# Deeper prefetch for the final paired gather: two index halves per slot in the last pass, split index and x loads on the sync queue, a separate pair-gather loop on Pool, and reordered Vector work in the norm stage

A Trainium2 kernel in raw Bass, reviewed for correctness before it was run.

## The reference

~~~python
import numpy as np
import jax
import jax.numpy as jnp
def _softmax(x, axis=-1):
    return jax.nn.softmax(x, axis=axis)
def _gelu(x):
    return jax.nn.gelu(x, approximate=True)
def _silu(x):
    return jax.nn.silu(x)
def _sigmoid(x):
    return jax.nn.sigmoid(x)
def _layernorm(x, axis=-1, eps=1e-05):
    m = jnp.mean(x, axis=axis, keepdims=True)
    v = jnp.var(x, axis=axis, keepdims=True)
    return (x - m) / jnp.sqrt(v + eps)
def _scatter_add(tgt, idx, src, axis=0):
    return tgt.at[idx].add(src)
def _segment_sum(src, seg, n):
    return jax.ops.segment_sum(src, seg, n)
kernel_name = 'mk_gnn_resnorm_d1_gnn_r32_f652a3'
def setup_inputs(seed: int=0):
    np.random.seed(seed)
    _w = jnp.asarray
    def _rec_inputs():
        import jax
        import jax.numpy as jnp
        _gk = jax.random.key(seed)
        x = -0.0005121 + 1.001 * jax.random.normal(jax.random.fold_in(_gk, 1), (50000, 64), jnp.float32)
        src = jax.random.randint(jax.random.fold_in(_gk, 2), (50000,), 0, 50000, jnp.int32)
        dst = jnp.minimum((50000 * jax.random.uniform(jax.random.fold_in(_gk, 3), (50000,)) ** 2.0).astype(jnp.int32), 49999)
        _o = jnp.argsort(dst, stable=True)
        src = src[_o]
        dst = dst[_o]
        return (x, src, dst)
    x, src, dst = _rec_inputs()
    def _L0_gnn_setup():
        import jax, jax.numpy as jnp
        import numpy as np
        N = 50000
        E = 25000
        D = 64
        L = 3
        def _edge_conv(x, src, dst, w1, bb1, w2, bb2):
            xi = x[dst]
            xj = x[src]
            m = jnp.concatenate([xi, xj - xi], axis=-1)
            h = jax.nn.relu(m @ w1 + bb1) @ w2 + bb2
            agg = jax.ops.segment_sum(h, dst, num_segments=N)
            cnt = jax.ops.segment_sum(jnp.ones((dst.shape[0],), h.dtype), dst, num_segments=N)
            return agg / jnp.maximum(cnt, 1.0)[:, None]
        key = jax.random.key(seed)
        k_x, k_e, k_w1, k_w2 = jax.random.split(key, 4)
        s = 0.05
        x = jax.random.normal(k_x, (N, D), jnp.float32)
        edge_index = jax.random.randint(k_e, (2, E), 0, N)
        W1 = jax.random.normal(k_w1, (L, 2 * D, 4 * D), jnp.float32) * s
        b1 = jnp.zeros((L, 4 * D), jnp.float32)
        W2 = jax.random.normal(k_w2, (L, 4 * D, D), jnp.float32) * s
        b2 = jnp.zeros((L, D), jnp.float32)
        return {'x': x, 'edge_index': edge_index, 'W1': W1, 'b1': b1, 'W2': W2, 'b2': b2}
    _L0_gnn_all = _L0_gnn_setup()
    _L0_gnn_in = {k: v for k, v in _L0_gnn_all.items() if k in ('W1', 'b1', 'W2', 'b2')}
    del _L0_gnn_all
    return {'x': x, 'src': src, 'dst': dst, 'L0_gnn_W1': _L0_gnn_in['W1'], 'L0_gnn_b1': _L0_gnn_in['b1'], 'L0_gnn_W2': _L0_gnn_in['W2'], 'L0_gnn_b2': _L0_gnn_in['b2']}
def reference(x, src, dst, L0_gnn_W1, L0_gnn_b1, L0_gnn_W2, L0_gnn_b2):
    import jax
    import jax.numpy as jnp
    def _L0_gnn_ref(x, edge_index, W1, b1, W2, b2):
        import jax, jax.numpy as jnp
        import numpy as np
        N = 50000
        E = 25000
        D = 64
        L = 3
        def _edge_conv(x, src, dst, w1, bb1, w2, bb2):
            xi = x[dst]
            xj = x[src]
            m = jnp.concatenate([xi, xj - xi], axis=-1)
            h = jax.nn.relu(m @ w1 + bb1) @ w2 + bb2
            agg = jax.ops.segment_sum(h, dst, num_segments=N)
            cnt = jax.ops.segment_sum(jnp.ones((dst.shape[0],), h.dtype), dst, num_segments=N)
            return agg / jnp.maximum(cnt, 1.0)[:, None]
        src = edge_index[0]
        dst = edge_index[1]
        for l in range(L):
            x = _edge_conv(x, src, dst, W1[l], b1[l], W2[l], b2[l])
            if l < L - 1:
                x = jax.nn.relu(x)
        return x
    edge_index = jnp.stack([src, dst])
    x = _layernorm(x + _L0_gnn_ref(x, edge_index, L0_gnn_W1, L0_gnn_b1, L0_gnn_W2, L0_gnn_b2), axis=-1)
    return x
_drawn_inputs = setup_inputs
def setup_inputs(seed=0):
    import zlib
    import numpy as np
    out = dict(_drawn_inputs(seed))
    spreads = {'L0_gnn_b1': (0.0, 0.1), 'L0_gnn_b2': (0.0, 0.1)}
    factors = {'L0_gnn_W1': 2.722}
    for name, (base, spread) in spreads.items():
        noise = np.random.default_rng([zlib.crc32(name.encode()), seed]).standard_normal(out[name].shape)
        drawn = base * np.exp(spread * noise) if base else spread * noise
        out[name] = jnp.asarray(drawn.astype(out[name].dtype))
    for name, factor in factors.items():
        out[name] = (out[name] * factor).astype(out[name].dtype)
    return out
~~~

## The kernel before

This version passed the check below.

Parts that the change does not touch are left out, as marked.

~~~python
from contextlib import ExitStack
import concourse.bass as bass
from concourse import mybir
F32 = mybir.dt.float32
BF16 = mybir.dt.bfloat16
I32 = mybir.dt.int32
I16 = mybir.dt.int16
U8 = mybir.dt.uint8
ALU = mybir.AluOpType
ACT = mybir.ActivationFunctionType
AX = mybir.AxisListType
P = 128
N = 50000
E = 50000
D = 64
HID = 256
HH = HID // P
L = 3
T = 4
G = T * P
NG = -(-max(N, E) // G)
R = NG * G
ZERO_ROW = R
W = D + 2
PITCH = 2 * D + 2
COUNT = D
SLOTS = 4
STEPS = NG // SLOTS
EPS = 1e-5
XT_SLOTS = 7
XT_ROUNDS = NG // XT_SLOTS
CHUNK = R // XT_ROUNDS
OH = 8
OH_ROUNDS = NG * T // OH
def uses(k):
    return -(-(NG - k) // SLOTS)
def program(nc, x, src, dst, dst_next, dst_prev, dst_line, dst_line_back, w1, b1, w2, b2, out):
    ctx = ExitStack()
    with ctx:
        def sb(name, shape, dt=F32):
            return ctx.enter_context(nc.sbuf_tensor(name, shape, dt))
        def ps(name, shape):
            return ctx.enter_context(nc.psum_tensor(name, shape, F32))
        def sem(name):
            return ctx.enter_context(nc.semaphore(name))
        def sems(name, n):
            return [sem(f"{name}{k}") for k in range(n)]
        node_table = nc.dram_tensor("node_table", [R, W], F32).ap()
        xi_rows = nc.dram_tensor("xi_rows", [R, D], F32).ap()
        edge_rows = [nc.dram_tensor(f"edge_rows{l}", [R + 1, D if l < L - 1 else 2 * D], F32).ap() for l in range(L)]
        goes_on = nc.dram_tensor("goes_on", [2, R], U8).ap()
        def by_group(table):
            return table[0:R, :].rearrange("(g p t) d -> g p (t d)", p=P, t=T)
        ident = sb("ident", [P, P])
# ... lines 55 to 104 left out
        inv = [sb(f"inv{k}", [P, 2, T]) for k in range(2)]
        total_of = [sb(f"total_of{k}", [P, T]) for k in range(SLOTS)]
        neg_mean = [sb(f"neg_mean{k}", [P, T]) for k in range(SLOTS)]
        var = [sb(f"var{k}", [P, 3, T]) for k in range(2)]
# ... lines 109 to 142 left out
        run_end_made = sem("run_end_made")
        idx_loaded = sems("idx_loaded", SLOTS)
        gathered = sems("gathered", SLOTS)
        near_loaded = sems("near_loaded", SLOTS)
        xi_stored = sems("xi_stored", SLOTS)
        turned = sem("turned")
        places_kept = sem("places_kept")
        feat_copied = sem("feat_copied")
        feat_filled = sem("feat_filled")
        hidden_made = sem("hidden_made")
        hidden_kept = sem("hidden_kept")
        value_made = sem("value_made")
        value_kept = sem("value_kept")
        summed = sem("summed")
        half_back = sem("half_back")
        back = sem("back")
        inv_step = sem("inv_step")
        rows_made = sem("rows_made")
        made_stored = sems("made_stored", SLOTS)
        behind_row_in = sem("behind_row_in")
        carried = sem("carried")
        behind_made = sem("behind_made")
        first_made = sem("first_made")
        pairs_added = sem("pairs_added")
        centred = sem("centred")
        cen_made = sem("cen_made")
        squared = sem("squared")
        root_made = sem("root_made")
        inv_made = sem("inv_made")
        passed = {e.engine: sem(name) for name, e in
                  (("passed_pool", nc.gpsimd), ("passed_sp", nc.sync), ("passed_dve", nc.vector), ("passed_pe", nc.tensor))}
        block = ctx.enter_context(nc.Block())
        def wait(eng, semaphore, value):
            if not isinstance(value, int) or value > 0:
                eng.wait_ge(semaphore, value)
        def exists(n):
            return not isinstance(n, int) or 0 <= n < NG
        def over_groups(eng, step, lag=0, first=1):
            for i in range(first):
                for k in range(SLOTS):
                    step(i, k)
            with eng.Fori(first, STEPS) as i:
                for k in range(SLOTS):
                    step(i, k)
            for n in range(STEPS * SLOTS, NG + lag):
                step(n // SLOTS, n % SLOTS)
        def wait_alone(eng, semaphore, value):
            wait(eng, semaphore, value)
            if not isinstance(value, int):
                eng.sem_inc(passed[eng.engine], 1)
        def slot_of(k, lag):
            return (k - lag) % SLOTS
        def slot_uses(i, k, lag):
            return i if k >= lag else i - 1
        assert SLOTS == 4
        def place_of(l, n):
            return NG - 1 - n if l == 1 else n
        def cols(n):
            return bass.ds(n * T, T)
        def edge_range(l, n):
            return (same_run_back if l == 1 else same_run)[:, bass.ds(n * G, G)]
        def along(l, ap):
            return ap[:, ::-1] if l == 1 else ap
        @block.sync
        def _(sp):
            sp.dma_start(dst_i[:, :], dst).then_inc(dst_in, 16)
            for a, ap in enumerate((dst_line, dst_line_back)):
                sp.dma_start(line[:, a, :], bass.AP(ap.tensor, 0, [[G, NG], [1, G + 1]])).then_inc(line_in, 16)
            sp.wait_ge(index_made, 1)
            sp.wait_ge(edges_in, 48)
            def first(i, k):
                n = i * SLOTS + k
                if exists(n):
                    wait(sp, xi_stored[k], 16 * i)
                    sp.dma_start(idx[k][:, :], dst_row[:, cols(n)]).then_inc(idx_loaded[k], 16)
                if exists(n - 2):
                    s = slot_of(k, 2)
                    sp.wait_ge(gathered[s], 16 * T * (slot_uses(i, k, 2) + 1))
                    if isinstance(n, int) and n - 2 + SLOTS >= NG:
                        sp.dma_start(idx[s][:, :], src_i[:, cols(s)]).then_inc(idx_loaded[s], 16)
                    sp.dma_start(by_group(xi_rows)[bass.ds(n - 2, 1), :, :].rearrange("a p (t d) -> p (a t) d", t=T),
                                 rows[s][:, :, 0:D]).then_inc(xi_stored[s], 16)
            over_groups(sp, first, lag=2)
            for l in range(L):
                near = by_group(xi_rows if l == 0 else edge_rows[l - 1])
                index = (src_i, end_of, start_of)[l]
                def load_index(i, k):
                    sp.dma_start(idx[k][:, :], index[:, cols(place_of(l, i * SLOTS + k))]).then_inc(idx_loaded[k], 16)
                def load_near(i, k):
                    sp.dma_start(rows[k][:, :, 0:D],
                                 near[bass.ds(place_of(l, i * SLOTS + k), 1), :, :].rearrange("a p (t d) -> p (a t) d", t=T))\
                        .then_inc(near_loaded[k], 16)
                if l == 0:
                    for k in range(SLOTS):
                        sp.wait_ge(xi_stored[k], 16 * uses(k))
                else:
                    if l == 1:
                        sp.wait_ge(places_kept, NG)
                    sp.wait_ge(turned, l * NG)
                    for k in range(SLOTS):
                        load_index(0, k)
                    for k in range(SLOTS):
                        sp.wait_ge(made_stored[k], 16 * uses(k) * l)
                for k in range(SLOTS):
                    load_near(0, k)
                if l == 1:
                    sp.dma_start(same_run[COUNT:COUNT + 1, G:R + G], same_run[COUNT + 1:COUNT + 2, G:R + G])\
                        .then_inc(behind_row_in, 16)
                def load(i, k):
                    if isinstance(i, int) and i == 0:
                        return
                    n = i * SLOTS + k
                    wait_alone(sp, turned, l * NG + n - SLOTS + 1)
                    if l == 0:
                        wait_alone(sp, places_kept, n - SLOTS + 1)
                    load_index(i, k)
                    load_near(i, k)
                over_groups(sp, load)
            def load_pair(i, k):
                n = i * SLOTS + k
                if isinstance(i, int) and i == 0:
                    sp.wait_ge(turned, L * NG)
                wait(sp, pairs_added, 2 * (n - SLOTS + 1))
                sp.dma_start(idx[k][:, 0:2], pair_row[:, bass.ds(n * 2, 2)]).then_inc(idx_loaded[k], 16)
                sp.dma_start(flat[k][:, T * D:2 * T * D], by_group(x)[bass.ds(n, 1), :, :].rearrange("a p n -> p (a n)"))\
                    .then_inc(near_loaded[k], 16)
            sp.wait_ge(facts_made, 3)
            over_groups(sp, load_pair)
            for k in range(SLOTS):
                sp.wait_ge(made_stored[k], 16 * uses(k) * (L + 1))
        @block.gpsimd
        def _(pool):
            pool.memset(w2_sb[:, :, :, :], 0.0)
            pool.memset(ident[:, :], 0.0)
            pool.memset(before[:, :], 1.0)
            pool.memset(eps[:, :], EPS)
            pool.memset(zeros16[:, :], 0.0)
            pool.iota(iota_lo[:, :], [[1, G]], base=0, channel_multiplier=0, allow_small_or_imprecise_dtypes=True)
            pool.iota(iota_hi[:, :], [[1, NG]], base=0, channel_multiplier=0, allow_small_or_imprecise_dtypes=True)
            pool.drain().then_inc(constants, 1)
            pool.affine_select(out=ident[:, :], in_=ident[:, :], compare_op=ALU.not_equal, fill=1.0,
                               base=0, pattern=[[-1, P]], channel_multiplier=1).then_inc(constants, 1)
            pool.affine_select(out=before[:, :], in_=before[:, :], compare_op=ALU.is_gt, fill=0.0,
                               base=0, pattern=[[1, NG]], channel_multiplier=-1).then_inc(constants, 1)
            def gather(table, turn, tiles, ready, places):
                last_row = pool.to_reg(table.shape[0] - 1)
                def step(i, k):
                    if isinstance(i, int) and i == 0:
                        ready(k)
                    wait_alone(pool, idx_loaded[k], 16 * (turn * uses(k) + i + 1))
                    for t in range(tiles):
                        pool.indirect_dma_start(
                            out=places(k, t), out_offset=None, in_=table,
                            in_offset=bass.IndirectOffsetOnAxis(ap=idx[k][:, t:t + 1], axis=0),
                            bounds_check=last_row).then_inc(gathered[k], 16)
                over_groups(pool, step)
            def nothing(k):
                pass
            def nodes_ready(k):
                if k == 0:
                    for j in range(XT_SLOTS):
                        pool.wait_ge(xt_stored[j], 16 * XT_ROUNDS)
            def edges_ready(l):
                def ready(k):
                    if k == 0:
                        pool.wait_ge(zero_row_in, 16 * L)
                        for j in range(SLOTS):
                            pool.wait_ge(made_stored[j], 16 * uses(j) * (l + 1))
                return ready
            def near_half(k, t):
                return rows[k][:, t, 0:D]
            def far_half(k, t):
                return rows[k][:, t, D:2 * D]
            def far_half_and_places(k, t):
                return rows[k][:, t, D:D + W]
            def pair(k, a):
                return flat[k][:, a * 2 * D:(a + 1) * 2 * D]
            gather(x, 0, T, nothing, near_half)
            gather(node_table, 1, T, nodes_ready, far_half_and_places)
            gather(edge_rows[0], 2, T, edges_ready(0), far_half)
            gather(edge_rows[1], 3, T, edges_ready(1), far_half)
            gather(edge_rows[2], 4, T // 2, edges_ready(2), pair)
        @block.tensor
        def _(pe):
            pe.wait_ge(constants, 1)
            pe.matmul(count_ps, zeros16[:, 0:NG], zeros16[:, :], start=True, stop=False)
            with pe.Fori(0, OH_ROUNDS) as i:
                for h in range(2):
                    pe.wait_ge(onehot_made, i * 2 + h + 1)
                    for t in range(OH // 2):
                        last = pe.matmul(count_ps, oh_hi[:, h, t, :], oh_lo[:, h, t, :], start=False, stop=False)
                    last.then_inc(onehot_used, 1)
            pe.matmul(count_ps, zeros16[:, 0:NG], zeros16[:, :], start=False, stop=True).then_inc(counted, 1)
            pe.wait_ge(constants, 3)
            pe.wait_ge(totals_made, 1)
            pe.matmul(prefix_ps, before[0:NG, :], total[:, :], start=True, stop=True).then_inc(prefixed, 1)
            for a, steps in enumerate((4, 5, 11, 11)):
                pe.wait_ge(upto_step, steps)
                for t in range(T):
                    last = pe.transpose(facts_ps[a][:, t, :], facts[:, a, t:G:T], ident[0:NG, 0:NG])
                last.then_inc(facts_turned, 1)
            pe.wait_ge(weights_made, 2)
            pe.wait_ge(weights_in, 16 * (2 + L + 2))
            for l in range(L):
                at = l * NG
                def stages(i, k):
                    n = i * SLOTS + k
                    if exists(n):
                        pe.wait_ge(gathered[k], 16 * T * ((l + 1) * uses(k) + i + 1))
                        pe.wait_ge(near_loaded[k], 16 * (l * uses(k) + i + 1))
                        wait(pe, feat_copied, at + n - 1)
                        if l:
                            wait(pe, feat_filled, at - NG + n - 1)
                        for t in range(T):
                            last = pe.transpose(feat_ps[k % 2][:, t:G:T], rows[k][:, t, 0:2 * D], ident[:, :])
                        last.then_inc(turned, 1)
                    def first_half_back():
                        if l == L - 1 and exists(n - 4):
                            wait(pe, rows_made, at + n - 4)
                            wait_alone(pe, summed, at + n - 3)
                            for t in range(T):
                                last = pe.transpose(back_ps[:, t, 0:D], sums[k % 2][0:D, 1 + t:G + 1:T], ident[0:D, 0:D])
                            last.then_inc(half_back, 1)
                    draining = isinstance(n, int) and n > NG - 1
                    if not draining:
                        first_half_back()
                    if exists(n - 1):
                        b = (k - 1) % 2
                        pe.wait_ge(feat_copied, at + n)
                        if l:
                            pe.wait_ge(feat_filled, at - NG + n)
                        wait(pe, hidden_kept, 2 * (at + n - 2))
                        for h in range(HH):
                            pe.matmul(hidden_ps[b][:, h, :], w1_sb[:, l, h * P:(h + 1) * P], feat[b][:, :],
                                      start=True, stop=True).then_inc(hidden_made, 1)
                    def sums_back():
                        if l < L - 1 and exists(n - 3):
                            wait(pe, rows_made, at + n - 3)
                            pe.wait_ge(summed, at + n - 2)
                            for t in range(T):
                                last = pe.transpose(back_ps[:, t, 0:D + 1], sums[(k - 3) % 2][0:D + 1, 1 + t:G + 1:T],
                                                    ident[0:D + 1, 0:D + 1])
                            last.then_inc(back, 1)
                        if l == L - 1 and exists(n - 4):
                            wait_alone(pe, half_back, n - 3)
                            wait_alone(pe, summed, at + n - 2)
# ... lines 389 to 391 left out
                    def second_product():
                        if exists(n - 2):
                            b = k % 2
                            width = D + 1 if l < L - 1 else D
                            pe.wait_ge(hidden_kept, 2 * (at + n - 1))
                            wait(pe, value_kept, at + n - 2)
                            for h in range(HH):
                                last = pe.matmul(value_ps[0:width, :], w2_sb[:, l, h, 0:width], hidden[b][:, h, :],
# ... lines 400 to 410 left out
        def _(act):
# ... lines 412 to 421 left out
            for l in range(L):
                act.dma_start(edge_rows[l][ZERO_ROW:ZERO_ROW + 1, :], zeros16[0:1, 0:2 * edge_rows[l].shape[1]].bitcast(F32))\
                    .then_inc(zero_row_in, 16)
            def table(i):
                for k in range(XT_SLOTS):
                    wait(act, xt_stored[k], 16 * i)
                    act.dma_start(xt[k][:, :, 0:D],
                                  by_group(x)[bass.ds(i * XT_SLOTS + k, 1), :, :].rearrange("a p (t d) -> p (a t) d", t=T))\
# ... lines 430 to 435 left out
                act.dma_start(same_run[0:D + 1, bass.ds(i * CHUNK, CHUNK)],
                              goes_on[0:1, bass.ds(i * CHUNK, CHUNK)].broadcast_to([D + 1, CHUNK])).then_inc(runs_in, 16)
                act.dma_start(same_run[D + 1:P, bass.ds(i * CHUNK + G, CHUNK)],
                              goes_on[0:1, bass.ds(i * CHUNK, CHUNK)].broadcast_to([P - D - 1, CHUNK])).then_inc(runs_in, 16)
                act.dma_start(same_run_back[:, bass.ds(i * CHUNK, CHUNK)],
                              goes_on[1:2, bass.ds(i * CHUNK, CHUNK)].broadcast_to([D + 1, CHUNK])).then_inc(runs_in, 16)
                if isinstance(i, int) and i == 0:
                    act.wait_ge(place_made, 2)
# ... lines 444 to 455 left out
            for l in range(L):
                at = l * NG
                def stages(i, k):
                    n = i * SLOTS + k
                    if exists(n):
                        wait(act, hidden_made, 2 * (at + n - 1))
                        act.wait_ge(turned, at + n + 1)
                        p0 = D if l else 0
                        act.activation(feat[k % 2][p0:P, :], feat_ps[k % 2][p0:P, :], ACT.Copy)\
                            .then_inc(feat_copied, 1)
                    if exists(n - 1):
                        b = (k - 1) % 2
                        wait(act, value_made, at + n - 2)
                        for h in range(HH):
                            act.wait_ge(hidden_made, 2 * (at + n - 1) + h + 1)
                            act.activation(hidden[b][:, h, :], hidden_ps[b][:, h, :], ACT.Relu,
                                           bias=b1_sb[:, l * HH + h:l * HH + h + 1]).then_inc(hidden_kept, 1)
                    def keep_value():
                        if exists(n - 2):
                            b = k % 2
                            width = D + 1 if l < L - 1 else D
                            wait(act, summed, at + n - 3)
                            act.wait_ge(value_made, at + n - 1)
                            act.activation(value[b][0:width, :], value_ps[0:width, :], ACT.Identity,
# ... lines 480 to 483 left out
                    if l == L - 1 and exists(n - 4):
                        wait(act, made_stored[k], 16 * (l * uses(k) + slot_uses(i, k, 4)))
                        act.wait_ge(back, at + n - 3)
                        act.activation(made[k][:, :], back_ps[:, :, :].rearrange("p t d -> p (t d)"), ACT.Copy)\
# ... lines 488 to 491 left out
                    if exists(n - lag):
                        s, width = slot_of(k, lag), edge_rows[l].shape[1]
                        act.wait_ge(rows_made, at + n - lag + 1)
                        act.dma_start(by_group(edge_rows[l])[bass.ds(place_of(l, n - lag), 1), :, :].rearrange("a p n -> p (a n)"),
                                      made[s][:, 0:T * width]).then_inc(made_stored[s], 16)
                over_groups(act, stages, lag=3 if l < L - 1 else 4)
            def norm(i, k):
                n = i * SLOTS + k
                if exists(n):
                    b = k % 2
                    wait(act, inv_made, n - 1)
                    act.wait_ge(centred, n + 1)
                    for t in range(T):
                        wait(act, squared, T * n + t)
                        act.activation(sq[:, :], res[k][:, t, :], ACT.Square, bias=neg_mean[k][:, t:t + 1],
                                       accum_out=var[b][:, 0, t:t + 1]).then_inc(squared, 1)
                    act.wait_ge(squared, T * (n + 1))
                    act.activation(var[b][:, 1, :], var[b][:, 0, :], ACT.Sqrt, bias=eps[:, :], scale=1.0 / D)\
# ... lines 510 to 517 left out
        def _(dve):
            dve.memset(b2_sb[D:D + 1, :], 1.0).then_inc(weights_made, 1)
            dve.wait_ge(dst_in, 16)
            dve.tensor_scalar(dst_row[:, :], dst_i[:, :], N - 1, None, ALU.min).then_inc(index_made, 1)
            dve.tensor_scalar(hi_i[:, :], dst_i[:, :], 9, None, ALU.logical_shift_right).then_inc(parts_cut, 1)
            dve.tensor_scalar(lo_i[:, :], dst_i[:, :], G - 1, None, ALU.bitwise_and).then_inc(parts_cut, 1)
            dve.wait_ge(parts_cut, 2)
            dve.tensor_copy(hi[:, :], hi_i[:, :]).then_inc(parts_made, 1)
# ... lines 526 to 535 left out
            def onehot(i):
                for h in range(2):
                    wait(dve, onehot_used, i * 2 + h - 1)
                    dve.tensor_tensor(oh_hi[:, h, :, :], iota_hi[:, :].unsqueeze(1).broadcast_to([P, q, NG]),
                                      hi[:, bass.ds(i * OH + h * q, q)].unsqueeze(2).broadcast_to([P, q, NG]),
# ... lines 541 to 552 left out
            dve.wait_ge(upto_step, 1)
            dve.tensor_scalar(upto[:, 1:G + 1], count_ps, upto[:, 0:1], None, ALU.add).then_inc(upto_step, 1)
            dve.wait_ge(upto_step, 2)
            dve.tensor_tensor(has[:, :], upto[:, 1:G + 1], upto[:, 0:G], ALU.is_gt).then_inc(upto_step, 1)
            dve.wait_ge(upto_step, 3)
            for a, (first, off) in enumerate(((1, -1.0), (0, 0.0))):
                dve.scalar_tensor_tensor(facts[:, a, :], upto[:, first:first + G], off - ZERO_ROW, has[:, :],
                                         ALU.add, ALU.mult).then_inc(upto_step, 1)
            for a in range(2):
                dve.wait_ge(facts_turned, a + 1)
                dve.tensor_scalar(place_t[:, a, :, :].rearrange("p h t -> p t h"), facts_ps[a], float(ZERO_ROW), None,
                                  ALU.add).then_inc(place_made, 1)
            dve.tensor_tensor(recip[:, :], upto[:, 1:G + 1], upto[:, 0:G], ALU.subtract).then_inc(upto_step, 1)
            dve.tensor_scalar(lone[:, :], has[:, 1:G:2], -1.0, 1.0, ALU.mult, ALU.add).then_inc(upto_step, 1)
            dve.wait_ge(upto_step, 7)
            dve.tensor_scalar(recip[:, :], recip[:, :], 1.0, None, ALU.max).then_inc(upto_step, 1)
            dve.tensor_tensor(facts[:, 3, 0:G:2], facts[:, 0, 0:G:2], lone[:, :], ALU.mult).then_inc(upto_step, 1)
            dve.wait_ge(upto_step, 9)
            dve.tensor_tensor(facts[:, 3, 0:G:2], facts[:, 3, 0:G:2], facts[:, 0, 1:G:2], ALU.add)
            dve.reciprocal(recip[:, :], recip[:, :]).then_inc(upto_step, 1)
            dve.wait_ge(upto_step, 10)
            dve.tensor_tensor(facts[:, 2, :], recip[:, :], has[:, :], ALU.mult).then_inc(facts_made, 1)
            dve.wait_ge(facts_made, 1)
            dve.tensor_tensor(facts[:, 3, 1:G:2], facts[:, 2, 0:G:2], has[:, 1:G:2], ALU.mult).then_inc(facts_made, 1)
            dve.wait_ge(facts_made, 2)
            dve.tensor_tensor(facts[:, 2, 0:G:2], facts[:, 2, 0:G:2], lone[:, :], ALU.mult).then_inc(upto_step, 1)
            dve.wait_ge(facts_turned, 4)
            dve.tensor_copy(own_scale.rearrange("p (h t) -> p t h", t=T), facts_ps[2])
            dve.tensor_copy(before_scale.rearrange("p (h t) -> p t h", t=2), facts_ps[3][:, 1:T:2, :])
            dve.tensor_scalar(pair_row.rearrange("p (h t) -> p t h", t=2), facts_ps[3][:, 0:T:2, :], float(ZERO_ROW), None,
                              ALU.add).then_inc(facts_made, 1)
            dve.wait_ge(weights_in, 16 * (2 + L + 2))
            dve.tensor_tensor(w1_sb[0:D, :, :], w1_sb[0:D, :, :], w1b_low[:, :, :], ALU.subtract).then_inc(weights_made, 1)
            dve.wait_ge(runs_in, 16 * 3 * XT_ROUNDS)
            dve.wait_ge(run_end_made, 2)
            for l in range(L):
                at = l * NG
                def stages(i, k):
                    n = i * SLOTS + k
                    if exists(n) and l == 0:
                        dve.wait_ge(gathered[k], 16 * T * (uses(k) + i + 1))
                        dve.tensor_copy(end_of[:, cols(n)], rows[k][:, :, 2 * D].bitcast(I32))
                        dve.tensor_copy(start_of[:, cols(n)], rows[k][:, :, 2 * D + 1].bitcast(I32)).then_inc(places_kept, 1)
                    if exists(n) and l:
                        wait(dve, hidden_made, 2 * (at + n - 1))
                        dve.wait_ge(turned, at + n + 1)
                        wait(dve, feat_filled, at - NG + n)
                        carry = 0.0 if isinstance(n, int) and n == 0 else along(l, feat[(k - 1) % 2][0:D, :])[:, G - 1:G]
                        dve.tensor_tensor_scan(along(l, feat[k % 2][0:D, :]), edge_range(l, n)[0:D, :],
                                               along(l, feat_ps[k % 2][0:D, :]), carry, ALU.mult, ALU.add)\
                            .then_inc(feat_filled, 1)
                    if l < L - 1 and exists(n - 3):
                        b, s = (k - 3) % 2, slot_of(k, 3)
                        m = n - 3
# ... lines 607 to 609 left out
                        wait_alone(dve, inv_step, 2 * (at + m) + 1)
                        dve.tensor_tensor(inv[b][:, 1, :], inv[b][:, 0, :], run_end[:, l, cols(g)], ALU.mult)\
                            .then_inc(inv_step, 1)
                        dve.wait_ge(inv_step, 2 * (at + m) + 2)
                        wait(dve, made_stored[s], 16 * (l * uses(s) + slot_uses(i, k, 3)))
                        dve.scalar_tensor_tensor(made[s][:, 0:T * D].rearrange("p (t d) -> p t d", t=T), back_ps[:, :, 0:D], 0.0,
                                                 inv[b][:, 1, :].unsqueeze(2).broadcast_to([P, T, D]), ALU.max, ALU.mult)\
                            .then_inc(rows_made, 1)
                    m = n - 2
                    b = k % 2
                    start = isinstance(m, int) and m == 0
                    if l < L - 1 and exists(m):
                        wait(dve, back, at + m - 1)
                        dve.wait_ge(value_kept, at + m + 1)
                        wait(dve, summed, at + m)
                        carry = 0.0 if start else along(l, sums[1 - b][0:D + 1, 1:G + 1])[:, G - 1:G]
                        dve.tensor_tensor_scan(along(l, sums[b][0:D + 1, 1:G + 1]), edge_range(l, m)[0:D + 1, :],
                                               along(l, value[b][0:D + 1, :]), carry, ALU.mult, ALU.add).then_inc(summed, 1)
                    if l == L - 1 and (exists(m) or (isinstance(m, int) and m == NG)):
                        last = isinstance(m, int) and m == NG
                        p0, p1 = (D if last else 0), (D if start else P)
                        dve.wait_ge(back, at + m - 1)
                        if not last:
                            dve.wait_ge(value_kept, at + m + 1)
                        dve.wait_ge(summed, at + m)
                        if not start:
                            dve.wait_ge(behind_made, m)
                        dve.tensor_tensor_scan(sums[b][p0:p1, 1:G + 1], same_run[p0:p1, bass.ds(m * G, G)], value[b][p0:p1, :],
                                               0.0 if start else sums[1 - b][p0:p1, G:G + 1], ALU.mult, ALU.add)\
                            .then_inc(summed, 1)
                        if start:
                            dve.memset(sums[b][0:D, 0:1], 0.0).then_inc(carried, 1)
                            dve.memset(sums[b][D:P, G:G + 1], 0.0).then_inc(carried, 1)
                        elif not last:
                            dve.tensor_copy(sums[b][0:D, 0:1], sums[1 - b][0:D, G:G + 1]).then_inc(carried, 1)
                        if not last:
                            dve.wait_ge(summed, at + m + 1)
                            dve.wait_ge(carried, m + 2)
                            dve.scalar_tensor_tensor(value[1 - b][D:P, :], same_run[0:D, bass.ds(m * G, G)], 0.0,
                                                     sums[b][0:D, 0:G], ALU.is_equal, ALU.mult).then_inc(behind_made, 1)
                if l == L - 1:
                    dve.wait_ge(behind_row_in, 16)
                over_groups(dve, stages, lag=3, first=2 if l == 0 else 1)
            def norm(i, k):
                n = i * SLOTS + k
                if exists(n - 1):
                    s = slot_of(k, 1)
                    dve.wait_ge(centred, n)
                    dve.tensor_tensor(cen[s][:, :, :], res[s][:, :, :],
                                      neg_mean[s][:, :].unsqueeze(2).broadcast_to([P, T, D]), ALU.add).then_inc(cen_made, 1)
                if exists(n):
                    dve.wait_ge(gathered[k], 16 * T * (L + 1) * uses(k) + 16 * (T // 2) * (i + 1))
                    dve.wait_ge(near_loaded[k], 16 * (L * uses(k) + i + 1))
                    xs = [flat[k][:, (T + t) * D:(T + t + 1) * D] for t in range(T)]
                    own = [flat[k][:, (t // 2) * 2 * D:(t // 2) * 2 * D + D] for t in range(T)]
                    ahead = [flat[k][:, (t // 2) * 2 * D + D:(t // 2 + 1) * 2 * D] for t in range(T)]
                    for t in (0, 2, 1, 3):
                        dve.scalar_tensor_tensor(res[k][:, t, :], own[t], own_scale[:, bass.ds(n * T + t, 1)], xs[t],
                                                 ALU.mult, ALU.add, accum_out=total_of[k][:, t:t + 1] if t % 2 else None)\
                            .then_inc(first_made, 1)
                if exists(n - 2):
                    b, s = k % 2, slot_of(k, 2)
                    dve.wait_ge(root_made, n - 1)
                    dve.reciprocal(var[b][:, 2, :], var[b][:, 1, :]).then_inc(inv_made, 1)
                if exists(n):
                    dve.wait_ge(first_made, T * n + 2)
                    for t in (0, 2):
                        dve.scalar_tensor_tensor(res[k][:, t, :], ahead[t], before_scale[:, bass.ds(n * 2 + t // 2, 1)],
                                                 res[k][:, t, :], ALU.mult, ALU.add, accum_out=total_of[k][:, t:t + 1])\
                            .then_inc(pairs_added, 1)
                if exists(n - 2):
                    dve.wait_ge(inv_made, n - 1)
                    dve.wait_ge(cen_made, n - 1)
                    dve.wait_ge(made_stored[s], 16 * (L * uses(s) + slot_uses(i, k, 2)))
                    dve.tensor_tensor(made[s][:, 0:T * D].rearrange("p (t d) -> p t d", t=T), cen[s][:, :, :],
                                      var[b][:, 2, :].unsqueeze(2).broadcast_to([P, T, D]), ALU.mult).then_inc(rows_made, 1)
                if exists(n):
                    dve.wait_ge(pairs_added, 2 * n + 2)
                    dve.wait_ge(first_made, T * (n + 1))
                    dve.tensor_scalar(neg_mean[k][:, :], total_of[k][:, :], -1.0 / D, None, ALU.mult)\
                        .then_inc(centred, 1)
            over_groups(dve, norm, lag=2)
def kernel(x, src, dst, L0_gnn_W1, L0_gnn_b1, L0_gnn_W2, L0_gnn_b2):
    import numpy as np
    import concourse.bacc as bacc
    from concourse.bass_utils import run_bass_kernel_spmd
    def pad(a, rows, fill):
        a = np.asarray(a)
        whole = np.full((rows,) + a.shape[1:], fill, a.dtype)
        whole[:a.shape[0]] = a
        return whole
    def by_tile(a):
        return np.ascontiguousarray(a.reshape(NG, P, T).transpose(1, 0, 2).reshape(P, NG * T))
    line = np.concatenate([np.full(1, -1, np.int32), pad(dst, R, N), np.full(1, N + 1, np.int32)])
    arrays = {
# ... lines 705 to 717 left out
    args = [nc.dram_tensor(name, a.shape, mybir.dt.from_np(a.dtype), kind="ExternalInput").ap()
            for name, a in arrays.items()]
    out = nc.dram_tensor("out_dram", (R, D), F32, kind="ExternalOutput").ap()
    program(nc, *args, out)
    result = run_bass_kernel_spmd(nc, [arrays], core_ids=[0])
    return result.results[0]["out_dram"][:N]
~~~

## The change

The last pass gathers two edge-row pairs per group, so it uses only two of the four columns in each `idx` slot. The change uses both column halves, which lets the sync queue load indices eight groups ahead while the x rows are loaded four groups behind them. Pool then has its indices on chip early and waits directly on `pairs_added` before refilling `flat`, instead of waiting for an index load that itself waited on `pairs_added`. On the Vector engine the first own-row product is moved ahead of the centring of the previous group.

~~~diff
--- before.py
+++ after.py
@@ -176,17 +176,17 @@
             if not isinstance(value, int) or value > 0:
                 eng.wait_ge(semaphore, value)
         def exists(n):
             return not isinstance(n, int) or 0 <= n < NG
-        def over_groups(eng, step, lag=0, first=1):
+        def over_groups(eng, step, lag=0, first=1, size=SLOTS):
             for i in range(first):
-                for k in range(SLOTS):
+                for k in range(size):
                     step(i, k)
-            with eng.Fori(first, STEPS) as i:
-                for k in range(SLOTS):
+            with eng.Fori(first, NG // size) as i:
+                for k in range(size):
                     step(i, k)
-            for n in range(STEPS * SLOTS, NG + lag):
-                step(n // SLOTS, n % SLOTS)
+            for n in range(NG // size * size, NG + lag):
+                step(n // size, n % size)
         def wait_alone(eng, semaphore, value):
             wait(eng, semaphore, value)
             if not isinstance(value, int):
                 eng.sem_inc(passed[eng.engine], 1)
@@ -258,17 +258,19 @@
                     load_index(i, k)
                     load_near(i, k)
                 over_groups(sp, load)
             def load_pair(i, k):
-                n = i * SLOTS + k
-                if isinstance(i, int) and i == 0:
-                    sp.wait_ge(turned, L * NG)
-                wait(sp, pairs_added, 2 * (n - SLOTS + 1))
-                sp.dma_start(idx[k][:, 0:2], pair_row[:, bass.ds(n * 2, 2)]).then_inc(idx_loaded[k], 16)
-                sp.dma_start(flat[k][:, T * D:2 * T * D], by_group(x)[bass.ds(n, 1), :, :].rearrange("a p n -> p (a n)"))\
-                    .then_inc(near_loaded[k], 16)
+                n = i * 2 * SLOTS + k
+                s, half = k % SLOTS, k // SLOTS
+                wait(sp, pairs_added, 2 * (n - 2 * SLOTS + 1))
+                if exists(n):
+                    sp.dma_start(idx[s][:, 2 * half:2 * half + 2], pair_row[:, bass.ds(n * 2, 2)]).then_inc(idx_loaded[s], 16)
+                if exists(n - SLOTS):
+                    sp.dma_start(flat[s][:, T * D:2 * T * D], by_group(x)[bass.ds(n - SLOTS, 1), :, :].rearrange("a p n -> p (a n)"))\
+                        .then_inc(near_loaded[s], 16)
             sp.wait_ge(facts_made, 3)
-            over_groups(sp, load_pair)
+            sp.wait_ge(turned, L * NG)
+            over_groups(sp, load_pair, lag=SLOTS, size=2 * SLOTS)
             for k in range(SLOTS):
                 sp.wait_ge(made_stored[k], 16 * uses(k) * (L + 1))
         @block.gpsimd
         def _(pool):
@@ -283,20 +285,36 @@
             pool.affine_select(out=ident[:, :], in_=ident[:, :], compare_op=ALU.not_equal, fill=1.0,
                                base=0, pattern=[[-1, P]], channel_multiplier=1).then_inc(constants, 1)
             pool.affine_select(out=before[:, :], in_=before[:, :], compare_op=ALU.is_gt, fill=0.0,
                                base=0, pattern=[[1, NG]], channel_multiplier=-1).then_inc(constants, 1)
-            def gather(table, turn, tiles, ready, places):
+            def gather(table, turn, ready, places):
                 last_row = pool.to_reg(table.shape[0] - 1)
                 def step(i, k):
                     if isinstance(i, int) and i == 0:
                         ready(k)
                     wait_alone(pool, idx_loaded[k], 16 * (turn * uses(k) + i + 1))
-                    for t in range(tiles):
+                    for t in range(T):
                         pool.indirect_dma_start(
                             out=places(k, t), out_offset=None, in_=table,
                             in_offset=bass.IndirectOffsetOnAxis(ap=idx[k][:, t:t + 1], axis=0),
                             bounds_check=last_row).then_inc(gathered[k], 16)
                 over_groups(pool, step)
+            def gather_pairs(table):
+                last_row = pool.to_reg(table.shape[0] - 1)
+                def step(i, k):
+                    n = i * 2 * SLOTS + k
+                    s, half = k % SLOTS, k // SLOTS
+                    if isinstance(n, int) and n == 0:
+                        edges_ready(L - 1)(0)
+                    wait_alone(pool, idx_loaded[s], 16 * ((L + 1) * uses(s) + i * 2 + half + 1))
+                    if not isinstance(n, int) or n >= SLOTS:
+                        wait_alone(pool, pairs_added, 2 * (n - SLOTS + 1))
+                    for a in range(T // 2):
+                        pool.indirect_dma_start(
+                            out=flat[s][:, a * 2 * D:(a + 1) * 2 * D], out_offset=None, in_=table,
+                            in_offset=bass.IndirectOffsetOnAxis(ap=idx[s][:, 2 * half + a:2 * half + a + 1], axis=0),
+                            bounds_check=last_row).then_inc(gathered[s], 16)
+                over_groups(pool, step, size=2 * SLOTS)
             def nothing(k):
                 pass
             def nodes_ready(k):
                 if k == 0:
@@ -314,15 +332,13 @@
             def far_half(k, t):
                 return rows[k][:, t, D:2 * D]
             def far_half_and_places(k, t):
                 return rows[k][:, t, D:D + W]
-            def pair(k, a):
-                return flat[k][:, a * 2 * D:(a + 1) * 2 * D]
-            gather(x, 0, T, nothing, near_half)
-            gather(node_table, 1, T, nodes_ready, far_half_and_places)
-            gather(edge_rows[0], 2, T, edges_ready(0), far_half)
-            gather(edge_rows[1], 3, T, edges_ready(1), far_half)
-            gather(edge_rows[2], 4, T // 2, edges_ready(2), pair)
+            gather(x, 0, nothing, near_half)
+            gather(node_table, 1, nodes_ready, far_half_and_places)
+            gather(edge_rows[0], 2, edges_ready(0), far_half)
+            gather(edge_rows[1], 3, edges_ready(1), far_half)
+            gather_pairs(edge_rows[2])
         @block.tensor
         def _(pe):
             pe.wait_ge(constants, 1)
             pe.matmul(count_ps, zeros16[:, 0:NG], zeros16[:, :], start=True, stop=False)
@@ -651,23 +667,27 @@
                     dve.wait_ge(behind_row_in, 16)
                 over_groups(dve, stages, lag=3, first=2 if l == 0 else 1)
             def norm(i, k):
                 n = i * SLOTS + k
+                if exists(n):
+                    dve.wait_ge(gathered[k], 16 * T * (L + 1) * uses(k) + 16 * (T // 2) * (i + 1))
+                    dve.wait_ge(near_loaded[k], 16 * (L * uses(k) + i + 1))
+                    xs = [flat[k][:, (T + t) * D:(T + t + 1) * D] for t in range(T)]
+                    own = [flat[k][:, (t // 2) * 2 * D:(t // 2) * 2 * D + D] for t in range(T)]
+                    ahead = [flat[k][:, (t // 2) * 2 * D + D:(t // 2 + 1) * 2 * D] for t in range(T)]
+                    def own_part(t):
+                        dve.scalar_tensor_tensor(res[k][:, t, :], own[t], own_scale[:, bass.ds(n * T + t, 1)], xs[t],
+                                                 ALU.mult, ALU.add, accum_out=total_of[k][:, t:t + 1] if t % 2 else None)\
+                            .then_inc(first_made, 1)
+                    own_part(0)
                 if exists(n - 1):
                     s = slot_of(k, 1)
                     dve.wait_ge(centred, n)
                     dve.tensor_tensor(cen[s][:, :, :], res[s][:, :, :],
                                       neg_mean[s][:, :].unsqueeze(2).broadcast_to([P, T, D]), ALU.add).then_inc(cen_made, 1)
                 if exists(n):
-                    dve.wait_ge(gathered[k], 16 * T * (L + 1) * uses(k) + 16 * (T // 2) * (i + 1))
-                    dve.wait_ge(near_loaded[k], 16 * (L * uses(k) + i + 1))
-                    xs = [flat[k][:, (T + t) * D:(T + t + 1) * D] for t in range(T)]
-                    own = [flat[k][:, (t // 2) * 2 * D:(t // 2) * 2 * D + D] for t in range(T)]
-                    ahead = [flat[k][:, (t // 2) * 2 * D + D:(t // 2 + 1) * 2 * D] for t in range(T)]
-                    for t in (0, 2, 1, 3):
-                        dve.scalar_tensor_tensor(res[k][:, t, :], own[t], own_scale[:, bass.ds(n * T + t, 1)], xs[t],
-                                                 ALU.mult, ALU.add, accum_out=total_of[k][:, t:t + 1] if t % 2 else None)\
-                            .then_inc(first_made, 1)
+                    for t in (2, 1, 3):
+                        own_part(t)
                 if exists(n - 2):
                     b, s = k % 2, slot_of(k, 2)
                     dve.wait_ge(root_made, n - 1)
                     dve.reciprocal(var[b][:, 2, :], var[b][:, 1, :]).then_inc(inv_made, 1)
~~~

## The check

The check is the build for the chip, then a run in the instruction-level simulator with its race detector on. The run must end, and the outputs must be finite and agree with the reference within bounds. The ways it can end:

A. it passes
B. a data race: two accesses to the same memory (SBUF, PSUM or DRAM) that nothing orders, a PSUM bank conflict among them
C. a semaphore race: a wait that different increments can meet, or an increment or clear that is not ordered with a wait and can change what the wait sees
D. deadlock or hang: instructions wait on each other for ever, whether the build finds the cycle, the simulator stops, or the run times out
E. NaN or inf turns up in an output or on the way
F. wrong values: finite, but they differ from the reference by more than the check allows
G. a read of memory that was never written or still holds another tile's data, or an access out of bounds
H. the build refuses the kernel: no space, an operand or instruction that the hardware rules do not allow, or a check of the builder such as low-precision accumulation
I. the chip stops the program with an error

## The review, before the run

Sizes: NG = 98, SLOTS = 4, and `uses` = 25, 25, 24, 24. Loops with `size=2 * SLOTS` run i = 0 in Python, `Fori(1, 12)`, then the tail from n = 96.

**Trip counts.** `load_pair` runs n = 0..101. `exists(n)` admits 98 index loads, and `exists(n - SLOTS)` admits x loads for groups 0..97. The slot is right because (n-4) % 4 = n % 4. Pool runs n = 0..97. Its last wait on slot 0 is 16*(100+24+0+1) = 2000 = 16*125, which matches five turns of 25 loads. Safe.

**`flat` first half (gather destination).** DVE reads it in `own_part` and in the `ahead` products. Pool refills it for group n after `wait_alone(pool, pairs_added, 2 * (n - SLOTS + 1))`, so group n-4 is finished. Groups 0..3 are covered because SP waits `turned >= L * NG` before any index load. Safe.

**`flat` second half (x rows).** Step n writes group n-4 after `pairs_added` reaches 2*(n-7), so group n-8, the previous user of the slot, is done. Only one `near_loaded[s]` DMA is outstanding, because group n-8's load was consumed before group n-4's is issued. Safe.

**`idx` bytes.** Step n overwrites the half last used by group n-8, whose gathers finished before its pairs were added. The other half occupies different columns. Safe as a memory access.

**Deadlock.** Pool n needs pairs n-4. That needs x(n-4), loaded at SP step n, which needs only pairs n-8. The chain always goes backwards. DVE waiting for `gathered` before centring n-1 adds no cycle.

**DVE reorder.** `own_part(0)` writes `res[k]`. ACT's squares of group n-4 are finished by then, because step n-1 waited for the root of group n-3. The issue order 0, 2, 1, 3 still fits `first_made >= T*n + 2`. Slot variable `s` is reassigned before its later use. Accumulators and numerics are unchanged.

**`idx_loaded[s]`, the place that deserves the least trust.** Previously the index load for n waited on `pairs_added` for n-4. That proved Pool had already passed its wait on the preceding load of that semaphore, so one DMA per semaphore was in flight. Now the load waits only for n-8, while groups n-4 and n still share `idx_loaded[s]`.

With numbers for slot 0: four earlier turns leave the semaphore at 1600. SP issues group 0 into columns 0:2 at step 0 and group 4 into columns 2:4 at step 4. No wait separates them, since `2 * (n - 2 * SLOTS + 1)` is not positive up to n = 7. Pool's wait for group 0 is `16 * ((L + 1) * uses(s) + i * 2 + half + 1)` = 1616. Either DMA's 16 increments, or a mixture, can meet it.

The same holds for groups 1 to 3 against groups 5 to 7. SP step 8 needs only pairs of group 0, while Pool may still be waiting for 1632 on behalf of group 4. For groups 0 to 3 no `pairs_added` wait follows to prove that the current index half arrived.

Issuing both loads from SP does not order their completions. The Trainium skill's "DMA: Bandwidth & Descriptors" says completion is not FIFO per issuing engine, and that two in-flight DMAs sharing a semaphore can satisfy an intermediate wait before the earlier one has landed. The older code keeps one partly waited DMA in flight per semaphore: `xi_stored`, `near_loaded` and `made_stored` are all split by slot. A semaphore per index half would restore that property here.

The remaining doubt is whether the detector treats two loads on one queue as completing in order. If it does, no other fault was found. If it tracks only memory, the same hole would appear as a race between the index write and the gather's read.

Chances: A 0.27, B 0.07, C 0.60, D 0.02, E 0.005, F 0.01, G 0.01, H 0.01, I 0.005.

Forecast: C.

## The result

The version failed with a semaphore race.

~~~text
SemaphoreRace: Pool (I-987) waits for semaphore $139 idx_loaded0 >= 1616, which can be met by SP (I-481) (incremented it to 1616) and also by SP (I-485) (incremented it to 1632): on hardware the wait may pass after either.
~~~

## The repair

A later version passed the same check. Against the failing version:

~~~diff
--- before.py
+++ after.py
@@ -19,19 +19,18 @@
 T = 4
 G = T * P
 NG = -(-max(N, E) // G)
 R = NG * G
 ZERO_ROW = R
 W = D + 2
 PITCH = 2 * D + 2
 COUNT = D
 SLOTS = 4
-STEPS = NG // SLOTS
 EPS = 1e-5
 XT_SLOTS = 7
 XT_ROUNDS = NG // XT_SLOTS
 CHUNK = R // XT_ROUNDS
 OH = 8
 OH_ROUNDS = NG * T // OH
 def uses(k):
     return -(-(NG - k) // SLOTS)
 def program(nc, x, src, dst, dst_next, dst_prev, dst_line, dst_line_back, w1, b1, w2, b2, out):
@@ -136,18 +135,19 @@
         xt_loaded = sems("xt_loaded", XT_SLOTS)
         xt_filled = sem("xt_filled")
         xt_stored = sems("xt_stored", XT_SLOTS)
         line_in = sem("line_in")
         line_compared = sem("line_compared")
         line_stored = sem("line_stored")
         runs_in = sem("runs_in")
         run_end_made = sem("run_end_made")
         idx_loaded = sems("idx_loaded", SLOTS)
+        pairs_loaded = sems("pairs_loaded", 2 * SLOTS)
         gathered = sems("gathered", SLOTS)
         near_loaded = sems("near_loaded", SLOTS)
         xi_stored = sems("xi_stored", SLOTS)
         turned = sem("turned")
         places_kept = sem("places_kept")
         feat_copied = sem("feat_copied")
         feat_filled = sem("feat_filled")
         hidden_made = sem("hidden_made")
         hidden_kept = sem("hidden_kept")
@@ -257,19 +257,19 @@
                         wait_alone(sp, places_kept, n - SLOTS + 1)
                     load_index(i, k)
                     load_near(i, k)
                 over_groups(sp, load)
             def load_pair(i, k):
                 n = i * 2 * SLOTS + k
                 s, half = k % SLOTS, k // SLOTS
                 wait(sp, pairs_added, 2 * (n - 2 * SLOTS + 1))
                 if exists(n):
-                    sp.dma_start(idx[s][:, 2 * half:2 * half + 2], pair_row[:, bass.ds(n * 2, 2)]).then_inc(idx_loaded[s], 16)
+                    sp.dma_start(idx[s][:, 2 * half:2 * half + 2], pair_row[:, bass.ds(n * 2, 2)]).then_inc(pairs_loaded[k], 16)
                 if exists(n - SLOTS):
                     sp.dma_start(flat[s][:, T * D:2 * T * D], by_group(x)[bass.ds(n - SLOTS, 1), :, :].rearrange("a p n -> p (a n)"))\
                         .then_inc(near_loaded[s], 16)
             sp.wait_ge(facts_made, 3)
             sp.wait_ge(turned, L * NG)
             over_groups(sp, load_pair, lag=SLOTS, size=2 * SLOTS)
             for k in range(SLOTS):
                 sp.wait_ge(made_stored[k], 16 * uses(k) * (L + 1))
         @block.gpsimd
@@ -299,19 +299,19 @@
                             bounds_check=last_row).then_inc(gathered[k], 16)
                 over_groups(pool, step)
             def gather_pairs(table):
                 last_row = pool.to_reg(table.shape[0] - 1)
                 def step(i, k):
                     n = i * 2 * SLOTS + k
                     s, half = k % SLOTS, k // SLOTS
                     if isinstance(n, int) and n == 0:
                         edges_ready(L - 1)(0)
-                    wait_alone(pool, idx_loaded[s], 16 * ((L + 1) * uses(s) + i * 2 + half + 1))
+                    wait_alone(pool, pairs_loaded[k], 16 * (i + 1))
                     if not isinstance(n, int) or n >= SLOTS:
                         wait_alone(pool, pairs_added, 2 * (n - SLOTS + 1))
                     for a in range(T // 2):
                         pool.indirect_dma_start(
                             out=flat[s][:, a * 2 * D:(a + 1) * 2 * D], out_offset=None, in_=table,
                             in_offset=bass.IndirectOffsetOnAxis(ap=idx[s][:, 2 * half + a:2 * half + a + 1], axis=0),
                             bounds_check=last_row).then_inc(gathered[s], 16)
                 over_groups(pool, step, size=2 * SLOTS)
             def nothing(k):
~~~

## Which parts matter

Each of these was run through the same check:

- only the part of the repair at lines 28 to 28 (from `STEPS = NG // SLOTS`) of the failing version: failed with a semaphore race, as before
- only the part of the repair at lines 145 to 145 (from `gathered = sems("gathered", SLOTS)`) of the failing version: failed with a semaphore race, as before
- the repair without its part at lines 28 to 28 (from `STEPS = NG // SLOTS`) of the failing version: passed the check
- the repair without its part at lines 266 to 266 (from `sp.dma_start(idx[s][:, 2 * half:2 * half + 2], pair_row[:, bass.ds(n *`) of the failing version: deadlocked ("DeadlockException: Deadlock detected! / simulate(): machine quiescent with 15 timeline(s) still parked — deadlock: /   core 0 I-2956: parked on DeviceAcquire { device: Engine { engine: Activation, component: WAIT_STAGE }, role: OTHER, parts: DeviceParts { mask: 65535, mode: 0 } }")
- the repair without its part at lines 308 to 308 (from `wait_alone(pool, idx_loaded[s], 16 * ((L + 1) * uses(s) + i * 2 + half`) of the failing version: deadlocked ("DeadlockException: Deadlock detected! / simulate(): machine quiescent with 15 timeline(s) still parked — deadlock: /   core 0 I-2968: parked on DeviceAcquire { device: Engine { engine: Activation, component: WAIT_STAGE }, role: OTHER, parts: DeviceParts { mask: 65535, mode: 0 } }")

## Why

**The fault.** The failing version shares one semaphore per slot between two index loads that can be in flight together. These are the lines:

- In `load_pair`: `wait(sp, pairs_added, 2 * (n - 2 * SLOTS + 1))`, followed by a load of `idx[s][:, 2 * half:2 * half + 2]` that ends in `.then_inc(idx_loaded[s], 16)`.
- In `gather_pairs`: `wait_alone(pool, idx_loaded[s], 16 * ((L + 1) * uses(s) + i * 2 + half + 1))`.

The two halves of an `idx` slot occupy different columns, so the bytes do not clash. The semaphore, however, is still indexed by `s = k % SLOTS`, so groups n and n+4 count on the same one.

**The arithmetic.** For slot 0, `uses(0)` is 25. Four earlier turns (the x gather and three layers) leave `idx_loaded0` at 4 × 25 × 16 = 1600. In the last pass Pool's wait for group 0 is 16 × (100 + 0 + 0 + 1) = 1616, the value in the message.

On SP the `pairs_added` value is not positive up to n = 7, so `wait` emits nothing. For n = 0 to 3, `exists(n - SLOTS)` is false and each step issues one index load. Step 4 issues its index load first. Group 4's load is therefore the fourth SP instruction after group 0's, which fits I-481 (to 1616) and I-485 (to 1632) if the numbers run in issue order. Nothing makes I-485 wait until Pool has passed 1616, so either load's increments can meet that wait.

The version before the change waited for `2 * (n - SLOTS + 1)`, which means group n-4's pairs were added. That proved Pool had already passed its wait on the previous load of the same semaphore. The new wait proves it only for group n-8.

**The repair.** `pairs_loaded = sems("pairs_loaded", 2 * SLOTS)` gives each index half its own semaphore. SP increments `pairs_loaded[k]`, and Pool waits `16 * (i + 1)` on it.

Two loads on one semaphore are now eight groups apart. The load for n+8 waits for `pairs_added` to reach 2(n+1), which needs group n's gather, which follows Pool's wait for group n. One load per semaphore is in flight again, so this cures the fault and does not merely quiet the checker. The wait distance and the eight-group lead are unchanged.

**What the part runs decide.**

- Declaring the semaphores alone fails as before.
- Removing `STEPS` alone also fails as before, and the repair without that removal passes. That line is clean-up only.
- The SP increment and the Pool wait must change together. With the SP line left old, SP's `load_pair` raises `idx_loaded` while Pool's first `gather_pairs` wait needs `pairs_loaded[0]` at 16, which nothing raises.
- With the Pool line left old, Pool needs 1616 while `idx_loaded0` stays at 1600.

In both of those cases Pool's gathers come after its wait in code. DVE's first `norm` step waits on `gathered[k]`, ACT's `norm` waits on `centred`, and SP at step 8 waits on `pairs_added`. So each of these waits, directly or through another, on Pool. Those deadlocks are mismatched halves of the repair and show no second fault.

**Not settled.** The message names only the first wait on slot 0. Later trips and the other slots have the same form, but no message names them. Which ACT instruction I-2956 or I-2968 is cannot be told. No run shows a gather actually reading stale indices.

## On a chip

It could do harm: the Trainium skill's "DMA: Bandwidth & Descriptors" says that when two DMAs in flight share a semaphore, the later one's early engine completions can fill the count before the earlier data has landed, and reports stale data seen on trn2. Here Pool could then gather with indices left from an earlier group, giving wrong rows with no error. No chip run is shown; for group 0 the wait comes only after `edges_ready(L - 1)`, which probably leaves the loads time to land, but nothing orders it.

## The review in hindsight

The forecast was right, and it named the semaphore, the value 1616 and the two loads (groups 0 and 4) that the numbers in the message point to. The deciding step was to keep two questions apart. The `idx` columns were found safe as memory, and the semaphore was then checked separately: "Now the load waits only for n-8, while groups n-4 and n still share `idx_loaded[s]`." Putting 1600 and 1616 on slot 0, and seeing that no wait is emitted up to n = 7, closed it.

The review left 0.27 on a pass because the detector might treat two loads on one queue as completing in order. The result settles that: both loads come from SP and the checker still objects.

Its suggested cure, "A semaphore per index half", is the repair that passed. The spaces it called safe (`flat`, `near_loaded`, the DVE reorder) are unchanged in the passing version. No real flaw is visible.

## What to carry to other kernels

When a change deepens prefetch by splitting a buffer, count the DMAs in flight per semaphore as well as per byte range. If a consumer waits for the first of two loads, the second must not be issued on the same semaphore until that wait is known to have passed or the first load is known to have landed. Relaxing a producer's wait from n-4 to n-8 doubles the loads that can be in flight per slot here, so a wait for each load on one semaphore per slot no longer tells them apart. Issuing both loads from one engine does not order their completions.
